# A change to a kernel

A Trainium2 kernel in raw Bass. Each change is traced through the code before it is run; then its result is given, and at the end why.

## The inputs

From the reference program:

~~~python
kernel_name = 'mk_gnn_resnorm_d1_gnn_r8_a1ea8f'
_drawn_inputs = setup_inputs
def setup_inputs(seed: int=0):
    np.random.seed(seed)
    _w = jnp.asarray
    def _rec_inputs():
        import jax
        import jax.numpy as jnp
        _gk = jax.random.key(seed)
        x = -0.0003713 + 1 * jax.random.normal(jax.random.fold_in(_gk, 1), (6250, 256), jnp.float32)
        src = jax.random.randint(jax.random.fold_in(_gk, 2), (100000,), 0, 6250, jnp.int32)
        dst = jnp.minimum((6250 * jax.random.uniform(jax.random.fold_in(_gk, 3), (100000,)) ** 2.0).astype(jnp.int32), 49999)
        _o = jnp.argsort(dst, stable=True)
        src = src[_o]
        dst = dst[_o]
        return (x, src, dst)
    x, src, dst = _rec_inputs()
    def _L0_gnn_setup():
        import jax, jax.numpy as jnp
        import numpy as np
        N_NODES = 6250
        N_EDGES = 100000
        D_IN = 256
        D_HID = 256
        D_OUT = 256
        key = jax.random.key(seed)
        k_x, k_e, k_w1, k_wm = jax.random.split(key, 4)
        input_matrix = jax.random.normal(k_x, (N_NODES, D_IN), dtype=jnp.float32)
        adjacency_coo_matrix = jax.random.randint(k_e, (2, N_EDGES), 0, N_NODES, dtype=jnp.int32)
        fc_w = jax.random.normal(k_w1, (D_IN, D_HID), dtype=jnp.float32) * (1.0 / np.sqrt(D_IN))
        fc_b = jnp.zeros((D_HID,), dtype=jnp.float32)
        lim = np.sqrt(6.0 / (D_IN + D_HID + D_OUT)).astype(np.float32)
        weights_matrix = jax.random.uniform(k_wm, (D_IN + D_HID, D_OUT), dtype=jnp.float32, minval=-lim, maxval=lim)
        return {'input_matrix': input_matrix, 'adjacency_coo_matrix': adjacency_coo_matrix, 'fc_w': fc_w, 'fc_b': fc_b, 'weights_matrix': weights_matrix}
    _L0_gnn_all = _L0_gnn_setup()
    _L0_gnn_in = {k: v for k, v in _L0_gnn_all.items() if k in ('fc_w', 'fc_b', 'weights_matrix')}
    del _L0_gnn_all
    return {'x': x, 'src': src, 'dst': dst, 'L0_gnn_fc_w': _L0_gnn_in['fc_w'], 'L0_gnn_fc_b': _L0_gnn_in['fc_b'], 'L0_gnn_weights_matrix': _L0_gnn_in['weights_matrix']}
def setup_inputs(seed=0):
    import zlib
    import numpy as np
    out = dict(_drawn_inputs(seed))
    spreads = {'L0_gnn_fc_b': (0.0, 0.1)}
    factors = {}
    for name, (base, spread) in spreads.items():
        noise = np.random.default_rng([zlib.crc32(name.encode()), seed]).standard_normal(out[name].shape)
        drawn = base * np.exp(spread * noise) if base else spread * noise
        out[name] = jnp.asarray(drawn.astype(out[name].dtype))
    for name, factor in factors.items():
        out[name] = (out[name] * factor).astype(out[name].dtype)
    return out
~~~

## The kernel

This version passes the check below. Parts that the changes do not touch are left out, as marked.

~~~python
from contextlib import ExitStack
import concourse.bass as bass
from concourse import mybir
ALU = mybir.AluOpType
ACT = mybir.ActivationFunctionType
F32 = mybir.dt.float32
BF16 = mybir.dt.bfloat16
I32 = mybir.dt.int32
P = 128
D = 256
DC = D // P
NODES = 6250
NP = 125
NT = NODES // NP
SPREAD = 112
EDGES = 100000
EC = EDGES // NP
LOGW = 10
W = 1 << LOGW
LOGN = LOGW + 7
HALF = W // 2
DST_BITS = 13
MARK = 0x20000000
PAD_KEY = float(2.0 ** 127)
BELOW = P // 2 * (W - EC)
STEP_RUNS = ([range(n, n + 1) for n in range(LOGW - 4)] + [range(n, n + 3) for n in (LOGW - 4, LOGW - 1)]
             + [range(n, n + 1) for n in range(LOGW + 2, LOGW + 6)])
SEG0 = MARK >> DST_BITS
ROUNDS = -(-EDGES // P)
HR = 17
BODIES = ROUNDS // (2 * HR)
GROUPS_OF_ROUNDS = [range(0, 4), range(4, 8), range(8, 12), range(12, 15), range(15, HR)]
FIX0 = P * ROUNDS
ZERO_ROW = FIX0 + P
TABLE = ZERO_ROW + 1
ROUNDER = float(3 << 22)
HG = 5
GROUPS = NT // HG
AHEAD = NT - 2 * BODIES
LOOPED = 6
NORM_AFTER = [[], [], [0], [1, 2], [3, 4]]
EPS = 1e-5
C_ID, C_TRI, C_IOTA, C_SIGN, C_ROW, C_ONE = 0, P, 2 * P, 3 * P, 3 * P + 8, 4 * P
C_ALL = 5 * P
def build(nc, x, src, dst, fc_w, fc_b, wm, consts, out):
    assert NP * NT == NODES and NP * EC == EDGES and 2 * HR * BODIES == ROUNDS and EC <= W
    ctx = ExitStack()
    with ctx:
        def sb(name, shape, dt):
            return ctx.enter_context(nc.sbuf_tensor(name, shape, dt))
        def ps(name, shape):
            return ctx.enter_context(nc.psum_tensor(name, shape, F32))
        def sem(name):
            return ctx.enter_context(nc.semaphore(name))
        keys_dram = nc.dram_tensor("sorted_keys", [P * W], F32).ap()
        h_dram = nc.dram_tensor("h_rows", [NODES, D], F32).ap()
        table = nc.dram_tensor("running_max", [TABLE, D], F32).ap()
        table_rounds = table[0:FIX0, :].rearrange("(p c) f -> p c f", c=ROUNDS)
        base = sb("base", [P, NT * D], F32)
        cst = sb("cst", [P, C_ALL], F32)
# ... lines 61 to 65 left out
        ring = sb("ring", [P, 2 * HR, D], F32)
        runmax = sb("runmax", [P, 2 * HR, D], F32)
# ... lines 68 to 71 left out
        node_p = sb("node_p", [P, ROUNDS], BF16)
        node_i = sb("node_i", [P, ROUNDS], BF16)
        nbr_now = sb("nbr_now", [P, 2, HR], I32)
        same_now = sb("same_now", [P, 2, HR], F32)
        iota = sb("iota", [P, P], BF16)
        hot_p = sb("hot_p", [P, 2, HR, P], BF16)
        hot_i = sb("hot_i", [P, 2, HR, NT], BF16)
        col = sb("col", [P, 16], F32)
        first_at = sb("first_at", [P, 1], I32)
        node_at = sb("node_at", [P, NT], I32)
        stats = sb("stats", [P, 2, HG, 6], F32)
        mv = sb("mv", [P, 2, HG, 2], F32)
        std = sb("std", [P, NT], F32)
        rstd = sb("rstd", [P, NT], F32)
# ... lines 86 to 90 left out
        flat = ring[:, :, :].rearrange("p a b -> p (a b)")
# ... lines 92 to 94 left out
        upper_half = flat[:, 3 * W + HALF:4 * W]
        src_in = flat[:, 4 * W:4 * W + EC].bitcast(I32)
        dst_in = flat[:, 5 * W:5 * W + EC].bitcast(I32)
# ... lines 98 to 102 left out
        hg = [runmax[:, (2 + s) * HG:(3 + s) * HG, :] for s in range(2)]
        first_rows = ring[:, 20, :]
        fix_rows = ring[:, 21, :]
        cnt, incl, last, first, e_p, s_p, t_a, t_b = (
            flat[:, 27 * D + n * 64:27 * D + n * 64 + NT] for n in range(8))
        agg = [ring[:, s * HG:(s + 1) * HG, :] for s in range(2)]
        tp = ps("tp", [P, W])
        bp = ps("bp", [P, W])
        xt_ps = ps("xt_ps", [P, 2, 512])
        mm_ps = ps("mm_ps", [P, 2, 512])
        cnt_ps = tp[:, 0:NT]
        off_ps = tp[:, HALF:HALF + 1]
        z_ps = bp[:, 0:D]
        wrow_ps = bp[:, HALF:HALF + P]
        carry_ps = xt_ps[:, 0, 0:D]
        y_ps = [mm_ps[:, 0, 0:D], mm_ps[:, 1, 0:D], bp[:, 0:D], bp[:, HALF:HALF + D], tp[:, 0:D]]
        ident = cst[:, C_ID:C_ID + P]
        tri = cst[:, C_TRI:C_TRI + P]
        ones = cst[:, C_ONE:C_ONE + P]
        L_FIRST, CONT, WHOLE, CARRY_ON, OFF = range(5)
        s_edges = sem("edges_loaded")
        s_consts = sem("consts_loaded")
        s_weights = sem("weights_loaded")
        s_x = [sem(f"x_loaded_{s}") for s in range(2)]
# ... lines 127 to 133 left out
        s_run = [sem(f"sort_steps_half_{h}") for h in range(2)]
        s_signed = sem("signed_pieces")
        s_tr = sem("sort_transposes")
# ... lines 137 to 150 left out
        s_rows = [[sem(f"rows_{h}_{g}") for g in range(len(GROUPS_OF_ROUNDS))] for h in range(2)]
        s_acc = sem("rounds_done")
        s_tab = [sem(f"table_stored_{h}") for h in range(2)]
        s_hot = sem("onehots_ready")
        s_hot_free = sem("onehots_free")
        s_cnt = sem("count_steps")
        s_off = sem("offsets_ready")
        s_first = sem("first_rows_loaded")
        s_zt = sem("carry_transposes")
        s_fix = sem("fix_steps")
# ... lines 161 to 172 left out
        s_norm = sem("tiles_normed")
        s_last = sem("last_group_normed")
        s_out = sem("out_stored")
        PARTS = (slice(0, SPREAD), slice(SPREAD, NP))
# ... lines 177 to 180 left out
        SETUP = 4
        PARTED = SETUP + LOGW * (LOGW - 1) // 2 + 1
# ... lines 183 to 187 left out
        def turned_end(k):
            return run_end[k - 1] + (k - LOGW)
        def turned_held(k):
            return (held[k - 1] + k - LOGW) % 2
        def half(h):
            return slice(h * HALF, (h + 1) * HALF)
        state = runmax[:, 2 * HR - 1, :]
        zeros_p, zeros_i = hot_p[:, 0, 0, :], hot_i[:, 0, 0, :]
        FIX_DONE = 6
        CNT_DONE = 19
        SAME_DECODED = 6
        DECODED = 18
        block = ctx.enter_context(nc.Block())
        @block.sync
        def _(sp):
            sp.dma_start(src_in[0:NP, :], src.rearrange("(p c) -> p c", c=EC)).then_inc(s_edges, 16)
            sp.dma_start(dst_in[0:NP, :], dst.rearrange("(p c) -> p c", c=EC)).then_inc(s_edges, 16)
            sp.dma_start(cst[:, :], consts).then_inc(s_consts, 16)
            def load_x(g):
                for part in PARTS:
                    sp.dma_start(xg[g % 2][part, :, :], x_tiles[part, g * HG:(g + 1) * HG, :]).then_inc(s_x[g % 2], 16)
# ... lines 209 to 224 left out
            def load_x_again(n, slot):
                sp.dma_start(x_again[0:NP, slot, :], x_rows[:, bass.ds(n * D, D)]).then_inc(s_x_again[slot], 16)
# ... lines 227 to 235 left out
            sp.dma_start(srt[:, 0:2 * HR + 1], chunks[:, 0:2 * HR + 1]).then_inc(s_srt_start, 16)
            sp.dma_start(srt[:, 2 * HR + 1:ROUNDS], chunks[:, 2 * HR + 1:]).then_inc(s_srt, 16)
            ends = keys_dram[BELOW - 1 + ROUNDS:BELOW - 1 + ROUNDS + P * ROUNDS].rearrange("(p c) -> p c", c=ROUNDS)
            sp.dma_start(srt[:, ROUNDS:ROUNDS + 1], ends[:, 0:1], allow_slow_non_contiguous=True).then_inc(s_srt, 16)
            with sp.Fori(0, BODIES) as i:
                for h in range(2):
                    sp.wait_ge(s_b_turned, AHEAD + 2 * i + h - 1)
                    load_x_again(AHEAD + 2 * i + h, h)
                    for rounds in GROUPS_OF_ROUNDS:
                        a, e = rounds.start, rounds.stop
                        sp.wait_ge(s_acc, 1 + 2 * HR * i + HR * h + e)
                        sp.dma_start(table_rounds[:, bass.ds(2 * HR * i + HR * h + a, e - a), :],
                                     runmax[:, h * HR + a:h * HR + e, :]).then_inc(s_tab[h], 16)
            sp.wait_ge(s_fix, FIX_DONE)
            sp.dma_start(table[FIX0:FIX0 + P, :], fix_rows).then_inc(s_fix_st, 16)
            def store(g):
                for part in PARTS:
                    sp.dma_start(out_rows[part, bass.ds(g * HG * D, HG * D)],
                                 base[part, bass.ds(g * HG * D, HG * D)]).then_inc(s_out, 16)
            with sp.Fori(0, GROUPS - 1) as g:
                sp.wait_ge(s_norm, g * HG + HG)
                store(g)
            sp.wait_ge(s_last, HG)
            store(GROUPS - 1)
            sp.wait_ge(s_out, 32 * GROUPS)
            for s in range(2):
                sp.wait_ge(s_h_st[s], 32 * (GROUPS // 2))
        @block.gpsimd
        def _(pool):
            pool.wait_ge(s_consts, 16)
            pool.wait_ge(s_weights, 64)
            for c in range(DC):
                diag = w_cat[:, c, D + c * P:D + (c + 1) * P]
                pool.tensor_tensor(diag, diag, ident, ALU.add)
            pool.tensor_copy(iota[:, :], cst[:, C_IOTA:C_IOTA + P])
            pool.memset(eps[:, :], EPS).then_inc(s_wcat, 1)
            for s in range(2):
                pool.wait_ge(s_h_st[s], 32 * (GROUPS // 2))
            with pool.Fori(0, BODIES) as i:
                for h in range(2):
                    pool.wait_ge(s_staged, 2 * i + h + 1)
                    pool.sem_inc(s_pool, 1)
                    for g, rounds in enumerate(GROUPS_OF_ROUNDS):
                        for r in rounds:
                            pool.indirect_dma_start(
                                ring[:, h * HR + r, :], None, h_dram,
                                bass.IndirectOffsetOnAxis(ap=nbr_now[:, h, r:r + 1], axis=0)).then_inc(s_rows[h][g], 16)
            for h in range(2):
                pool.wait_ge(s_tab[h], 16 + 16 * len(GROUPS_OF_ROUNDS) * BODIES)
            pool.indirect_dma_start(first_rows, None, table[0:FIX0, :],
                                    bass.IndirectOffsetOnAxis(ap=first_at[:, :], axis=0)).then_inc(s_first, 16)
            pool.wait_ge(s_cnt, CNT_DONE)
            pool.wait_ge(s_fix_st, 16)
            for t in range(NT):
                if t >= 2 * HG:
                    pool.wait_ge(s_at, t - 2 * HG + 1)
                pool.indirect_dma_start(agg[t // HG % 2][:, t % HG, :], None, table,
                                        bass.IndirectOffsetOnAxis(ap=node_at[:, t:t + 1], axis=0)).then_inc(s_agg[t % (2 * HG)], 16)
        def turn_x(pe, rows, slot):
            for c in range(DC):
                ins = pe.transpose(xt_ps[:, slot, c * P:c * P + NP], rows[0:NP, c * P:(c + 1) * P], ident[0:NP, 0:NP])
            return ins
        def h_products(pe, g, s):
            def turn(j):
                slot = (s * HG + j) % 2
                if j == 0:
                    pe.wait_ge(s_x[s], 16 * (g - s) + 32)
                pe.wait_ge(s_xt_c, g * HG + j + 1)
                turn_x(pe, xg[s][:, j, :], slot).then_inc(s_xt_t, 1)
# ... lines 305 to 316 left out
        def copy_turned(act, turned, copied, n, slot):
            act.wait_ge(turned, n + 1)
            act.copy(xt[:, slot, :, 0:NP],
                     xt_ps[:, slot, 0:D].rearrange("p (c n) -> p c n", c=DC)[:, :, 0:NP]).then_inc(copied, 1)
# ... lines 321 to 330 left out
        def level_base(k, per_level):
            return per_level * (k - LOGW - 1)
        def pairs(buf, d):
            v = buf.rearrange("p (a two d) -> p a two d", two=2, d=d)
            return v[:, :, 0, :], v[:, :, 1, :]
        @block.tensor
        def _(pe):
# ... lines 338 to 343 left out
            for k in range(LOGW + 1, LOGN + 1):
                for n, b in enumerate((4, 5, 6, 7, 0, 1, 2, 3)):
                    if n % 2 == 0:
                        pe.wait_ge(s_signed, level_base(k, 4) + n // 2 + 1)
                    ins = pe.transpose(tp[:, b * P:(b + 1) * P], signed[:, b * P:(b + 1) * P], ident)
                    if n % 4 == 3:
                        ins.then_inc(s_tr, 1)
                for n, b in enumerate((4, 5, 6, 7, 0, 1, 2, 3)):
                    if n % 4 == 0:
                        pe.wait_ge(s_run[b // 4], turned_end(k))
                    ins = pe.transpose(bp[:, b * P:(b + 1) * P], keys[turned_held(k)][:, b * P:(b + 1) * P], ident)
                    if n % 4 == 3:
                        ins.then_inc(s_tr, 1)
                g = LOOPED + k - LOGW - 1
                if g < GROUPS:
                    h_products(pe, g, g % 2)
            def turn_base(n, slot):
                pe.wait_ge(s_x_again[slot], 8 * (n - slot) + 16)
                pe.wait_ge(s_b_copied, n + 1)
                turn_x(pe, x_again[:, slot, :], slot).then_inc(s_b_turned, 1)
            def product_base(n, slot):
                pe.wait_ge(s_b_copied, n + 3)
                pe.wait_ge(s_base, n + 1)
                for c in range(DC):
                    ins = pe.matmul(mm_ps[0:NP, slot, 0:D], xt[:, slot, c, 0:NP], w_cat[:, c, D:2 * D],
                                    start=(c == 0), stop=(c == DC - 1))
                ins.then_inc(s_b_mm, 1)
# ... lines 371 to 378 left out
            with pe.Fori(0, BODIES) as i:
                for h in range(2):
                    turn_base(AHEAD + 2 * i + h, h)
                    pe.wait_ge(s_hot, 2 * i + h + 1)
                    for r in range(HR):
                        ins = pe.matmul(cnt_ps, hot_p[:, h, r, :], hot_i[:, h, r, :], start=False, stop=False,
                                        skip_group_check=True)
                    ins.then_inc(s_hot_free, 1)
                    product_base(AHEAD + 2 * i + h, h)
            pe.wait_ge(s_acc, 1 + ROUNDS)
            for c in range(DC):
                ins = pe.transpose(z_ps[:, c * P:(c + 1) * P], state[:, c * P:(c + 1) * P], ident)
            ins.then_inc(s_zt, 1)
            pe.wait_ge(s_fix, 5)
            for c in range(DC):
                ins = pe.transpose(carry_ps[:, c * P:(c + 1) * P], carry_t[:, c, 0:P], ident)
            ins.then_inc(s_zt, 1)
            pe.wait_ge(s_cnt, 2)
            pe.matmul(off_ps, tri, incl[:, NT - 1:NT], start=True, stop=True).then_inc(s_off, 1)
            def turn(g, s, j):
                slot = (s * HG + j) % 2
                pe.wait_ge(s_agg[s * HG + j], 8 * (g - s) + 16)
                pe.wait_ge(s_at_c, g * HG + j + 1)
                for c in range(DC):
                    ins = pe.transpose(xt_ps[:, slot, c * P:(c + 1) * P], agg[s][:, j, c * P:(c + 1) * P], ident)
                ins.then_inc(s_at, 1)
# ... lines 405 to 414 left out
            def tail_group(g, s, more=True):
                for j in range(HG):
                    if j + 1 < HG:
                        turn(g, s, j + 1)
                    elif more:
                        turn(g + 1, 1 - s, 0)
                    product(g, s, j)
# ... lines 422 to 427 left out
        def _(act):
# ... lines 429 to 438 left out
            for k in range(LOGW + 1, LOGN + 1):
                for n, h in enumerate((1, 0)):
                    act.wait_ge(s_run[h], run_end[k - 1])
                    for q in (2 * h, 2 * h + 1):
                        cols = slice(q * W // 4, (q + 1) * W // 4)
                        act.mul(signed[:, cols], keys[held[k - 1]][:, cols],
                                cst[:, C_SIGN + k - LOGW:C_SIGN + k - LOGW + 1]).then_inc(s_signed, 1)
                    act.wait_ge(s_tr, level_base(k, 4) + n + 1)
                    act.copy(upper[:, h * HALF // 2:(h + 1) * HALF // 2].rearrange("p (a d) -> p a d", d=1 << (k - LOGW - 1)),
                             pairs(tp[:, half(h)], 1 << (k - LOGW - 1))[1]).then_inc(s_up, 1)
                act.wait_ge(s_tr, level_base(k, 4) + 3)
                act.copy(upper_half, bp[:, half(1)]).then_inc(s_up, 1)
                g = LOOPED + k - LOGW - 1
                if g < GROUPS:
                    h_evacuate(act, g, g % 2)
            def stage_neighbours(h, t):
                return act.copy(nbr_now[:, h, :], nbr[:, bass.ds(t, HR)])
            def stage_same(h, t):
                return act.copy(same_now[:, h, :], same[:, bass.ds(t, HR)])
            def base_tile(n, slot):
                copy_turned(act, s_b_turned, s_b_copied, n, slot)
                act.wait_ge(s_b_mm, n + 1)
                act.copy(base[0:NP, bass.ds(n * D, D)], mm_ps[0:NP, slot, 0:D]).then_inc(s_base, 1)
# ... lines 462 to 477 left out
            def deviation(g, s):
                act.wait_ge(s_var, g + 1)
                act.activation(std[0:NP, bass.ds(g * HG, HG)], mv[0:NP, s, :, 1], ACT.Sqrt,
                               bias=eps[0:NP, :]).then_inc(s_std, 1)
            def normalise(n, scaled=None):
                if scaled is not None:
                    act.wait_ge(s_scale, scaled)
                y = base[0:NP, bass.ds(n * D, D)]
                act.activation(y, y, ACT.Identity, bias=shift[0:NP, bass.ds(n, 1)],
                               scale=rstd[0:NP, bass.ds(n, 1)]).then_inc(s_norm, 1)
            def tail_group(g, s, warm):
                for j in range(HG):
                    copy_turned(act, s_at, s_at_c, g * HG + j, (s * HG + j) % 2)
                    if j == 3 and warm > 0:
                        deviation(g - 1, 1 - s)
                    if warm > 1:
                        for r in NORM_AFTER[j]:
                            normalise((g - 2) * HG + r, g - 1 if r == 0 else None)
# ... lines 496 to 498 left out
                tail_group(2 * b, 0, 2)
                tail_group(2 * b + 1, 1, 2)
            for n in range(NT - 2 * HG, NT - HG):
                if n == NT - HG - 2:
                    deviation(GROUPS - 1, 1)
                normalise(n, GROUPS - 1 if n == NT - 2 * HG else None)
        @block.vector
        def _(dve):
            dve.sem_inc(s_sum, HG)
            dve.memset(state, 0.0).then_inc(s_acc, 1)
            dve.memset(keys[1], PAD_KEY)
            dve.memset(keys[0][:, EC:W], PAD_KEY).then_inc(s_sort, 1)
            dve.wait_ge(s_sort, 1)
            dve.wait_ge(s_edges, 32)
            dve.tensor_scalar(key_bits[0:NP, 0:EC], src_in[0:NP, :], DST_BITS, MARK, ALU.logical_shift_left,
                              ALU.bitwise_or).then_inc(s_sort, 1)
            dve.wait_ge(s_sort, 2)
            dve.tensor_tensor(key_bits[0:NP, 0:EC], key_bits[0:NP, 0:EC], dst_in[0:NP, :], ALU.bitwise_or).then_inc(s_sort, 1)
            dve.wait_ge(s_sort, 3)
            dve.wait_ge(s_consts, 16)
            dve.tensor_scalar(keys[0][:, 0:EC], keys[1][:, 0:EC], cst[:, C_SIGN:C_SIGN + 1], None, ALU.mult).then_inc(s_sort, 1)
            def exchange(low, high, out_low, out_high):
                dve.tensor_tensor(out_low, low, high, ALU.min)
                return dve.tensor_tensor(out_high, low, high, ALU.max)
            def used(d):
                return -(-EC // (2 * d)) * 2 * d
# ... lines 525 to 542 left out
            def half_step(k, h, n):
# ... lines 544 to 555 left out
                if n == LOGW - 1:
                    dve.wait_ge(s_up, level_base(k + 1, 3) + 2 - h)
                    low = pairs(tp[:, cols], d)[0]
                    high = upper[:, h * HALF // 2:(h + 1) * HALF // 2].rearrange("p (a d) -> p a d", d=d)
                else:
                    low, high = pairs(keys[now][:, cols], d)
                exchange(low, high, *pairs(keys[1 - now][:, cols], d)).then_inc(s_run[h], 1)
            for k in range(LOGW, LOGN + 1):
                if k > LOGW:
                    dve.wait_ge(s_up, level_base(k, 3) + 3)
                    dve.wait_ge(s_tr, level_base(k, 4) + 4)
                    out = keys[1 - turned_held(k)]
                    dve.tensor_tensor(out[:, half(1)], bp[:, half(0)], upper_half, ALU.max).then_inc(s_run[1], 1)
                    dve.tensor_tensor(out[:, half(0)], bp[:, half(0)], upper_half, ALU.min).then_inc(s_run[0], 1)
                n_steps = LOGW - 1 + (k + 1 - LOGW if k < LOGN else 0)
                for run in STEP_RUNS:
                    for h in (1, 0):
                        for n in run:
                            if n < n_steps:
                                half_step(k, h, n)
            def linked(semaphore, start=0):
                count = start
                def link(ins):
                    nonlocal count
                    count += 1
                    ins.then_inc(semaphore, 1)
                    dve.wait_ge(semaphore, count)
                return link
# ... lines 584 to 601 left out
                                   accum_out=col[:, L_FIRST:L_FIRST + 1]))
            link(dve.tensor_scalar(col[:, WHOLE:WHOLE + 1], col[:, L_FIRST:L_FIRST + 1], float(ROUNDS), None, ALU.is_equal))
            link(dve.tensor_tensor(col[:, CARRY_ON:CARRY_ON + 1], col[:, WHOLE:WHOLE + 1], col[:, CONT:CONT + 1], ALU.mult))
            link(dve.tensor_tensor(first_at[:, :], col[:, L_FIRST:L_FIRST + 1], cst[:, C_ROW:C_ROW + 1], ALU.add))
            link(dve.memset(hot_p[:, 0, 0, :], 0.0))
            link(dve.memset(hot_i[:, 0, 0, :], 0.0))
            fix = linked(s_fix)
            fix(dve.tensor_scalar(w_diag[:, :], ident, col[:, CARRY_ON:CARRY_ON + 1], None, ALU.mult))
            fix(dve.memset(carry_t[:, :, 0:1], 0.0))
            dve.wait_ge(s_zt, 1)
            fix(dve.tensor_copy(w_row[:, :], wrow_ps))
            dve.wait_ge(s_wcat, 1)
            dve.wait_ge(s_same, 2)
            with dve.Fori(0, BODIES) as i:
                for h in range(2):
                    t0 = 2 * HR * i + HR * h
                    dve.wait_ge(s_tab[h], 16 * len(GROUPS_OF_ROUNDS) * i + 16)
                    for g, rounds in enumerate(GROUPS_OF_ROUNDS):
                        if g == 0:
                            dve.wait_ge(s_hot_free, 2 * i + h + 1)
                            dve.tensor_tensor(hot_p[:, h, :, :], iota[:, :].unsqueeze(1).to_broadcast([P, HR, P]),
                                              node_p[:, bass.ds(t0, HR)].unsqueeze(2).to_broadcast([P, HR, P]), ALU.is_equal)
                            dve.tensor_tensor(hot_i[:, h, :, :], iota[:, 0:NT].unsqueeze(1).to_broadcast([P, HR, NT]),
                                              node_i[:, bass.ds(t0, HR)].unsqueeze(2).to_broadcast([P, HR, NT]),
                                              ALU.is_equal).then_inc(s_hot, 1)
                        dve.wait_ge(s_rows[h][g], 16 * len(rounds) * i + 16 * len(rounds))
                        for r in rounds:
                            dve.wait_ge(s_acc, t0 + r + 1)
                            slot = h * HR + r
                            dve.scalar_tensor_tensor(out=runmax[:, slot, :], in0=runmax[:, slot - 1 if slot else 2 * HR - 1, :],
                                                     scalar=same_now[:, h, r:r + 1], in1=ring[:, slot, :],
                                                     op0=ALU.mult, op1=ALU.max).then_inc(s_acc, 1)
            dve.wait_ge(s_zt, 2)
            for c in range(DC):
                fix(dve.tensor_tensor_scan(carry_t[:, c, 1:P + 1], w_row[:, :], z_ps[:, c * P:(c + 1) * P], 0.0, ALU.mult, ALU.max))
            link = linked(s_cnt)
            dve.wait_ge(s_hot_free, 2 + 2 * BODIES)
            link(dve.tensor_copy(cnt, cnt_ps))
            link(dve.tensor_tensor_scan(incl, ones[:, 0:NT], cnt, 0.0, ALU.mult, ALU.add))
            dve.wait_ge(s_off, 1)
            link(dve.tensor_copy(col[:, OFF:OFF + 1], off_ps))
            link(dve.tensor_scalar(last, incl, col[:, OFF:OFF + 1], -1.0, ALU.add, ALU.add))
            link(dve.tensor_tensor(first, last, cnt, ALU.subtract))
            middle = (ROUNDS - 1) / 2.0
            link(dve.tensor_scalar(e_p, last, 1.0 / ROUNDS, -middle / ROUNDS, ALU.mult, ALU.add))
            link(dve.tensor_scalar(e_p, e_p, ROUNDER, None, ALU.add))
            link(dve.tensor_scalar(e_p, e_p, -ROUNDER, None, ALU.add))
            link(dve.tensor_scalar(s_p, first, 1.0 / ROUNDS, (1 - middle) / ROUNDS, ALU.mult, ALU.add))
            link(dve.tensor_scalar(s_p, s_p, ROUNDER, None, ALU.add))
            link(dve.tensor_scalar(s_p, s_p, -ROUNDER, None, ALU.add))
            link(dve.tensor_tensor(t_a, e_p, s_p, ALU.not_equal))
            link(dve.tensor_tensor(t_b, e_p, last, ALU.subtract))
            link(dve.scalar_tensor_tensor(out=t_b, in0=t_b, scalar=float(FIX0), in1=t_a, op0=ALU.add, op1=ALU.mult))
            link(dve.tensor_tensor(last, last, t_b, ALU.add))
            link(dve.tensor_scalar(t_a, cnt, 0.0, None, ALU.is_equal))
            link(dve.tensor_scalar(t_b, last, -1.0, float(ZERO_ROW), ALU.mult, ALU.add))
            link(dve.tensor_tensor(t_b, t_b, t_a, ALU.mult))
            link(dve.tensor_tensor(node_at[:, :], last, t_b, ALU.add))
            dve.wait_ge(s_zt, 3)
            dve.wait_ge(s_first, 16)
            dve.scalar_tensor_tensor(out=fix_rows, in0=carry_ps, scalar=col[:, CONT:CONT + 1], in1=first_rows,
                                     op0=ALU.mult, op1=ALU.max).then_inc(s_fix, 1)
            def scales(g, s):
                cols = bass.ds(g * HG, HG)
                dve.wait_ge(s_std, g + 1)
                dve.reciprocal(rstd[0:NP, cols], std[0:NP, cols]).then_inc(s_rstd, 1)
                dve.wait_ge(s_rstd, g + 1)
                dve.scalar_tensor_tensor(out=shift[0:NP, cols], in0=mv[0:NP, s, :, 0], scalar=-1.0,
                                         in1=rstd[0:NP, cols], op0=ALU.mult, op1=ALU.mult).then_inc(s_scale, 1)
            def tail_group(g, s, warm):
                def add(j):
                    n = g * HG + j
                    dve.wait_ge(s_y, n + 1)
                    y = base[0:NP, bass.ds(n * D, D)]
                    dve.tensor_tensor(y, y_ps[j][0:NP, :], y, ALU.add).then_inc(s_sum, 1)
                def statistics(j):
                    n = g * HG + j
                    dve.wait_ge(s_sum, n + HG + 1)
                    dve.sem_inc(s_seen, 1)
                    dve.bn_stats(stats[0:NP, s, j, :], base[0:NP, bass.ds(n * D, D)]).then_inc(s_stat, 1)
                if isinstance(g, int) and g == 0:
                    dve.wait_ge(s_base, 2 + NT)
                add(0)
                for j in range(HG):
                    if j + 1 < HG:
                        add(j + 1)
                    statistics(j)
                    if warm and j == 3:
                        scales(g - 1, 1 - s)
                dve.wait_ge(s_stat, g * HG + HG)
                dve.sem_inc(s_seen, 1)
                for j in range(HG):
                    ins = dve.bn_aggr(mv[0:NP, s, j, :], stats[0:NP, s, j, :])
                ins.then_inc(s_var, 1)
            tail_group(0, 0, False)
            tail_group(1, 1, True)
            with dve.Fori(1, GROUPS // 2) as b:
                tail_group(2 * b, 0, True)
                tail_group(2 * b + 1, 1, True)
            scales(GROUPS - 1, 1)
            dve.wait_ge(s_scale, GROUPS)
            for n in range(NT - HG, NT):
                y = base[0:NP, n * D:(n + 1) * D]
                dve.tensor_scalar(y, y, rstd[0:NP, n:n + 1], shift[0:NP, n:n + 1], ALU.mult, ALU.add).then_inc(s_last, 1)
def kernel(x, src, dst, L0_gnn_fc_w, L0_gnn_fc_b, L0_gnn_weights_matrix):
    import numpy as np
    import concourse.bacc as bacc
    from concourse.bass_utils import run_bass_kernel_spmd
    p = np.arange(P)
    consts = np.zeros((P, C_ALL), np.float32)
    consts[:, C_ID:C_ID + P] = np.eye(P)
    consts[:, C_TRI:C_TRI + P] = p[:, None] < p[None, :]
    consts[:, C_IOTA:C_IOTA + P] = p[None, :]
    down = [(p >> n) & 1 for n in range(8)]
    for n in range(8):
        consts[:, C_SIGN + n] = 1 - 2 * (down[n] if n == 0 else down[n] ^ down[n - 1])
    consts[:, C_ROW] = p * ROUNDS - 1
    consts[:, C_ONE:C_ONE + P] = 1
    given = {"x": x, "src": src, "dst": dst, "fc_w": L0_gnn_fc_w, "fc_b": L0_gnn_fc_b,
             "wm": L0_gnn_weights_matrix, "consts": consts}
    nc = bacc.Bacc("TRN2", target_bir_lowering=False, num_devices=1)
    arrays, args = {}, []
    for name, a in given.items():
        a = np.ascontiguousarray(a)
        arrays[f"in_{name}"] = a
        args.append(nc.dram_tensor(f"in_{name}", a.shape, mybir.dt.from_np(a.dtype), kind="ExternalInput").ap())
    out = nc.dram_tensor("out_y", (NODES, D), F32, kind="ExternalOutput").ap()
    build(nc, *args, out)
    return run_bass_kernel_spmd(nc, [arrays], core_ids=[0]).results[0]["out_y"]
~~~

## The check

Each version is built for the chip and then run in the instruction-level simulator with its race detector on. The run must end, and the outputs must be finite and agree with the reference within bounds. A version can fail by a data race, a semaphore race, a deadlock, NaN or inf, wrong values, a read of memory that it has not written, or a refusal by the build. The simulator fills memory that was never written with NaN and refuses most reads of bytes that still belong to an earlier tile. The race detector takes semaphore waits and drains, with what follows from them, as order. Queue order serves between TensorE's matmuls and transposes, except in the row-tile case below; on another engine it does not order a compute instruction's write after an earlier compute instruction's read, whatever the distance. It also counts as data races, when nothing orders them, two engines on one PSUM bank and 32-partition quadrant, reads included; two matmuls from different row tiles of one tiling mode into one bank and quadrant; and two Pool instructions in which different Q7 cores both read or both write the same 16 partitions, the cores being counted from each operand's start partition. A wait on an engine's compute instruction covers its earlier compute instructions. Most reads of SBUF or PSUM bytes last written under another tensor's name are refused, padding included.

## Change 1, to the kernel above

~~~diff
--- before.py
+++ after.py
@@ -79,6 +79,7 @@
         col = sb("col", [P, 16], F32)
         first_at = sb("first_at", [P, 1], I32)
         node_at = sb("node_at", [P, NT], I32)
+        node_math = sb("node_math", [P, 8, NT], F32)
         stats = sb("stats", [P, 2, HG, 6], F32)
         mv = sb("mv", [P, 2, HG, 2], F32)
         std = sb("std", [P, NT], F32)
@@ -103,8 +104,9 @@
         hg = [runmax[:, (2 + s) * HG:(3 + s) * HG, :] for s in range(2)]
         first_rows = ring[:, 20, :]
         fix_rows = ring[:, 21, :]
+        late_rows = ring[:, 22, :]
         cnt, incl, last, first, e_p, s_p, t_a, t_b = (
-            flat[:, 27 * D + n * 64:27 * D + n * 64 + NT] for n in range(8))
+            node_math[:, n, :] for n in range(8))
         agg = [ring[:, s * HG:(s + 1) * HG, :] for s in range(2)]
         tp = ps("tp", [P, W])
         bp = ps("bp", [P, W])
@@ -119,8 +121,10 @@
         ident = cst[:, C_ID:C_ID + P]
         tri = cst[:, C_TRI:C_TRI + P]
         ones = cst[:, C_ONE:C_ONE + P]
-        L_FIRST, CONT, WHOLE, CARRY_ON, OFF = range(5)
-        s_edges = sem("edges_loaded")
+        LATE = len(GROUPS_OF_ROUNDS[-1])
+        L_FIRST, CONT, WHOLE, CARRY_ON, OFF, EARLY, ENDS_AT = range(7)
+        s_src = sem("src_loaded")
+        s_dst = sem("dst_loaded")
         s_consts = sem("consts_loaded")
         s_weights = sem("weights_loaded")
         s_x = [sem(f"x_loaded_{s}") for s in range(2)]
@@ -151,6 +155,7 @@
         s_rows = [[sem(f"rows_{h}_{g}") for g in range(len(GROUPS_OF_ROUNDS))] for h in range(2)]
         s_acc = sem("rounds_done")
         s_tab = [sem(f"table_stored_{h}") for h in range(2)]
+        s_tab_end = [sem(f"last_group_stored_{h}") for h in range(2)]
         s_hot = sem("onehots_ready")
         s_hot_free = sem("onehots_free")
         s_cnt = sem("count_steps")
@@ -193,15 +198,16 @@
             return slice(h * HALF, (h + 1) * HALF)
         state = runmax[:, 2 * HR - 1, :]
         zeros_p, zeros_i = hot_p[:, 0, 0, :], hot_i[:, 0, 0, :]
-        FIX_DONE = 6
+        CARRIED = 5 + LATE
+        FIX_DONE = CARRIED + 2
         CNT_DONE = 19
         SAME_DECODED = 6
-        DECODED = 18
+        DECODED = 19 + LATE
         block = ctx.enter_context(nc.Block())
         @block.sync
         def _(sp):
-            sp.dma_start(src_in[0:NP, :], src.rearrange("(p c) -> p c", c=EC)).then_inc(s_edges, 16)
-            sp.dma_start(dst_in[0:NP, :], dst.rearrange("(p c) -> p c", c=EC)).then_inc(s_edges, 16)
+            sp.dma_start(src_in[0:NP, :], src.rearrange("(p c) -> p c", c=EC)).then_inc(s_src, 16)
+            sp.dma_start(dst_in[0:NP, :], dst.rearrange("(p c) -> p c", c=EC)).then_inc(s_dst, 16)
             sp.dma_start(cst[:, :], consts).then_inc(s_consts, 16)
             def load_x(g):
                 for part in PARTS:
@@ -243,9 +249,10 @@
                     load_x_again(AHEAD + 2 * i + h, h)
                     for rounds in GROUPS_OF_ROUNDS:
                         a, e = rounds.start, rounds.stop
+                        stored = s_tab[h] if e < HR else s_tab_end[h]
                         sp.wait_ge(s_acc, 1 + 2 * HR * i + HR * h + e)
                         sp.dma_start(table_rounds[:, bass.ds(2 * HR * i + HR * h + a, e - a), :],
-                                     runmax[:, h * HR + a:h * HR + e, :]).then_inc(s_tab[h], 16)
+                                     runmax[:, h * HR + a:h * HR + e, :]).then_inc(stored, 16)
             sp.wait_ge(s_fix, FIX_DONE)
             sp.dma_start(table[FIX0:FIX0 + P, :], fix_rows).then_inc(s_fix_st, 16)
             def store(g):
@@ -255,7 +262,8 @@
             with sp.Fori(0, GROUPS - 1) as g:
                 sp.wait_ge(s_norm, g * HG + HG)
                 store(g)
-            sp.wait_ge(s_last, HG)
+            sp.wait_ge(s_last, HG - 2)
+            sp.wait_ge(s_norm, NT - HG + 2)
             store(GROUPS - 1)
             sp.wait_ge(s_out, 32 * GROUPS)
             for s in range(2):
@@ -281,9 +289,11 @@
                                 ring[:, h * HR + r, :], None, h_dram,
                                 bass.IndirectOffsetOnAxis(ap=nbr_now[:, h, r:r + 1], axis=0)).then_inc(s_rows[h][g], 16)
             for h in range(2):
-                pool.wait_ge(s_tab[h], 16 + 16 * len(GROUPS_OF_ROUNDS) * BODIES)
+                pool.wait_ge(s_tab[h], 16 + 16 * (len(GROUPS_OF_ROUNDS) - 1) * BODIES)
+            pool.wait_ge(s_tab_end[0], 16 + 16 * BODIES)
             pool.indirect_dma_start(first_rows, None, table[0:FIX0, :],
                                     bass.IndirectOffsetOnAxis(ap=first_at[:, :], axis=0)).then_inc(s_first, 16)
+            pool.wait_ge(s_tab_end[1], 16 + 16 * BODIES)
             pool.wait_ge(s_cnt, CNT_DONE)
             pool.wait_ge(s_fix_st, 16)
             for t in range(NT):
@@ -344,7 +354,7 @@
             for k in range(LOGW + 1, LOGN + 1):
                 for n, b in enumerate((4, 5, 6, 7, 0, 1, 2, 3)):
                     if n % 2 == 0:
-                        pe.wait_ge(s_signed, level_base(k, 4) + n // 2 + 1)
+                        pe.wait_ge(s_signed, level_base(k, 5) + n // 2 + 1)
                     ins = pe.transpose(tp[:, b * P:(b + 1) * P], signed[:, b * P:(b + 1) * P], ident)
                     if n % 4 == 3:
                         ins.then_inc(s_tr, 1)
@@ -352,7 +362,7 @@
                     if n % 4 == 0:
                         pe.wait_ge(s_run[b // 4], turned_end(k))
                     ins = pe.transpose(bp[:, b * P:(b + 1) * P], keys[turned_held(k)][:, b * P:(b + 1) * P], ident)
-                    if n % 4 == 3:
+                    if n in (3, 5, 7):
                         ins.then_inc(s_tr, 1)
                 g = LOOPED + k - LOGW - 1
                 if g < GROUPS:
@@ -385,16 +395,16 @@
                                         skip_group_check=True)
                     ins.then_inc(s_hot_free, 1)
                     product_base(AHEAD + 2 * i + h, h)
+            pe.wait_ge(s_cnt, 2)
+            pe.matmul(off_ps, tri, incl[:, NT - 1:NT], start=True, stop=True).then_inc(s_off, 1)
             pe.wait_ge(s_acc, 1 + ROUNDS)
             for c in range(DC):
                 ins = pe.transpose(z_ps[:, c * P:(c + 1) * P], state[:, c * P:(c + 1) * P], ident)
             ins.then_inc(s_zt, 1)
-            pe.wait_ge(s_fix, 5)
+            pe.wait_ge(s_fix, CARRIED)
             for c in range(DC):
                 ins = pe.transpose(carry_ps[:, c * P:(c + 1) * P], carry_t[:, c, 0:P], ident)
             ins.then_inc(s_zt, 1)
-            pe.wait_ge(s_cnt, 2)
-            pe.matmul(off_ps, tri, incl[:, NT - 1:NT], start=True, stop=True).then_inc(s_off, 1)
             def turn(g, s, j):
                 slot = (s * HG + j) % 2
                 pe.wait_ge(s_agg[s * HG + j], 8 * (g - s) + 16)
@@ -443,10 +453,10 @@
                         cols = slice(q * W // 4, (q + 1) * W // 4)
                         act.mul(signed[:, cols], keys[held[k - 1]][:, cols],
                                 cst[:, C_SIGN + k - LOGW:C_SIGN + k - LOGW + 1]).then_inc(s_signed, 1)
-                    act.wait_ge(s_tr, level_base(k, 4) + n + 1)
+                    act.wait_ge(s_tr, level_base(k, 5) + n + 1)
                     act.copy(upper[:, h * HALF // 2:(h + 1) * HALF // 2].rearrange("p (a d) -> p a d", d=1 << (k - LOGW - 1)),
                              pairs(tp[:, half(h)], 1 << (k - LOGW - 1))[1]).then_inc(s_up, 1)
-                act.wait_ge(s_tr, level_base(k, 4) + 3)
+                act.wait_ge(s_tr, level_base(k, 5) + 3)
                 act.copy(upper_half, bp[:, half(1)]).then_inc(s_up, 1)
                 g = LOOPED + k - LOGW - 1
                 if g < GROUPS:
@@ -499,20 +509,25 @@
                 tail_group(2 * b, 0, 2)
                 tail_group(2 * b + 1, 1, 2)
             for n in range(NT - 2 * HG, NT - HG):
-                if n == NT - HG - 2:
+                if n == NT - HG - 3:
                     deviation(GROUPS - 1, 1)
                 normalise(n, GROUPS - 1 if n == NT - 2 * HG else None)
+            normalise(NT - 2, GROUPS)
+            normalise(NT - 1)
         @block.vector
         def _(dve):
             dve.sem_inc(s_sum, HG)
+            for h in range(2):
+                dve.sem_inc(s_tab_end[h], 16)
             dve.memset(state, 0.0).then_inc(s_acc, 1)
             dve.memset(keys[1], PAD_KEY)
             dve.memset(keys[0][:, EC:W], PAD_KEY).then_inc(s_sort, 1)
             dve.wait_ge(s_sort, 1)
-            dve.wait_ge(s_edges, 32)
+            dve.wait_ge(s_src, 16)
             dve.tensor_scalar(key_bits[0:NP, 0:EC], src_in[0:NP, :], DST_BITS, MARK, ALU.logical_shift_left,
                               ALU.bitwise_or).then_inc(s_sort, 1)
             dve.wait_ge(s_sort, 2)
+            dve.wait_ge(s_dst, 16)
             dve.tensor_tensor(key_bits[0:NP, 0:EC], key_bits[0:NP, 0:EC], dst_in[0:NP, :], ALU.bitwise_or).then_inc(s_sort, 1)
             dve.wait_ge(s_sort, 3)
             dve.wait_ge(s_consts, 16)
@@ -563,10 +578,14 @@
             for k in range(LOGW, LOGN + 1):
                 if k > LOGW:
                     dve.wait_ge(s_up, level_base(k, 3) + 3)
-                    dve.wait_ge(s_tr, level_base(k, 4) + 4)
                     out = keys[1 - turned_held(k)]
-                    dve.tensor_tensor(out[:, half(1)], bp[:, half(0)], upper_half, ALU.max).then_inc(s_run[1], 1)
-                    dve.tensor_tensor(out[:, half(0)], bp[:, half(0)], upper_half, ALU.min).then_inc(s_run[0], 1)
+                    for q in range(2):
+                        dve.wait_ge(s_tr, level_base(k, 5) + 4 + q)
+                        a, e = q * HALF // 2, (q + 1) * HALF // 2
+                        high = dve.tensor_tensor(out[:, HALF + a:HALF + e], bp[:, a:e], upper_half[:, a:e], ALU.max)
+                        low = dve.tensor_tensor(out[:, a:e], bp[:, a:e], upper_half[:, a:e], ALU.min)
+                    high.then_inc(s_run[1], 1)
+                    low.then_inc(s_run[0], 1)
                 n_steps = LOGW - 1 + (k + 1 - LOGW if k < LOGN else 0)
                 for run in STEP_RUNS:
                     for h in (1, 0):
@@ -602,7 +621,11 @@
                                    accum_out=col[:, L_FIRST:L_FIRST + 1]))
             link(dve.tensor_scalar(col[:, WHOLE:WHOLE + 1], col[:, L_FIRST:L_FIRST + 1], float(ROUNDS), None, ALU.is_equal))
             link(dve.tensor_tensor(col[:, CARRY_ON:CARRY_ON + 1], col[:, WHOLE:WHOLE + 1], col[:, CONT:CONT + 1], ALU.mult))
-            link(dve.tensor_tensor(first_at[:, :], col[:, L_FIRST:L_FIRST + 1], cst[:, C_ROW:C_ROW + 1], ALU.add))
+            link(dve.tensor_scalar(col[:, EARLY:EARLY + 1], col[:, L_FIRST:L_FIRST + 1], float(ROUNDS - LATE), None, ALU.min))
+            link(dve.tensor_tensor(first_at[:, :], col[:, EARLY:EARLY + 1], cst[:, C_ROW:C_ROW + 1], ALU.add))
+            for n in range(LATE):
+                link(dve.tensor_scalar(col[:, ENDS_AT + n:ENDS_AT + n + 1], col[:, L_FIRST:L_FIRST + 1],
+                                       float(ROUNDS - LATE + n + 1), None, ALU.is_equal))
             link(dve.memset(hot_p[:, 0, 0, :], 0.0))
             link(dve.memset(hot_i[:, 0, 0, :], 0.0))
             fix = linked(s_fix)
@@ -610,57 +633,74 @@
             fix(dve.memset(carry_t[:, :, 0:1], 0.0))
             dve.wait_ge(s_zt, 1)
             fix(dve.tensor_copy(w_row[:, :], wrow_ps))
+            def node_rows():
+                link = linked(s_cnt)
+                dve.wait_ge(s_hot_free, 2 + 2 * BODIES)
+                link(dve.tensor_copy(cnt, cnt_ps))
+                link(dve.tensor_tensor_scan(incl, ones[:, 0:NT], cnt, 0.0, ALU.mult, ALU.add))
+                dve.wait_ge(s_off, 1)
+                link(dve.tensor_copy(col[:, OFF:OFF + 1], off_ps))
+                link(dve.tensor_scalar(last, incl, col[:, OFF:OFF + 1], -1.0, ALU.add, ALU.add))
+                link(dve.tensor_tensor(first, last, cnt, ALU.subtract))
+                middle = (ROUNDS - 1) / 2.0
+                link(dve.tensor_scalar(e_p, last, 1.0 / ROUNDS, -middle / ROUNDS, ALU.mult, ALU.add))
+                link(dve.tensor_scalar(e_p, e_p, ROUNDER, None, ALU.add))
+                link(dve.tensor_scalar(e_p, e_p, -ROUNDER, None, ALU.add))
+                link(dve.tensor_scalar(s_p, first, 1.0 / ROUNDS, (1 - middle) / ROUNDS, ALU.mult, ALU.add))
+                link(dve.tensor_scalar(s_p, s_p, ROUNDER, None, ALU.add))
+                link(dve.tensor_scalar(s_p, s_p, -ROUNDER, None, ALU.add))
+                link(dve.tensor_tensor(t_a, e_p, s_p, ALU.not_equal))
+                link(dve.tensor_tensor(t_b, e_p, last, ALU.subtract))
+                link(dve.scalar_tensor_tensor(out=t_b, in0=t_b, scalar=float(FIX0), in1=t_a, op0=ALU.add, op1=ALU.mult))
+                link(dve.tensor_tensor(last, last, t_b, ALU.add))
+                link(dve.tensor_scalar(t_a, cnt, 0.0, None, ALU.is_equal))
+                link(dve.tensor_scalar(t_b, last, -1.0, float(ZERO_ROW), ALU.mult, ALU.add))
+                link(dve.tensor_tensor(t_b, t_b, t_a, ALU.mult))
+                link(dve.tensor_tensor(node_at[:, :], last, t_b, ALU.add))
             dve.wait_ge(s_wcat, 1)
             dve.wait_ge(s_same, 2)
-            with dve.Fori(0, BODIES) as i:
+            def half_of_rounds(i, h):
+                t0 = 2 * HR * i + HR * h
+                dve.wait_ge(s_tab[h], 16 * (len(GROUPS_OF_ROUNDS) - 1) * i + 16)
+                dve.wait_ge(s_tab_end[h], 16 * i + 16)
+                for g, rounds in enumerate(GROUPS_OF_ROUNDS):
+                    if isinstance(i, int) and h == 1 and g == 1:
+                        node_rows()
+                    if g == 0:
+                        dve.wait_ge(s_hot_free, 2 * i + h + 1)
+                        dve.tensor_tensor(hot_p[:, h, :, :], iota[:, :].unsqueeze(1).to_broadcast([P, HR, P]),
+                                          node_p[:, bass.ds(t0, HR)].unsqueeze(2).to_broadcast([P, HR, P]), ALU.is_equal)
+                        dve.tensor_tensor(hot_i[:, h, :, :], iota[:, 0:NT].unsqueeze(1).to_broadcast([P, HR, NT]),
+                                          node_i[:, bass.ds(t0, HR)].unsqueeze(2).to_broadcast([P, HR, NT]),
+                                          ALU.is_equal).then_inc(s_hot, 1)
+                    dve.wait_ge(s_rows[h][g], 16 * len(rounds) * i + 16 * len(rounds))
+                    for r in rounds:
+                        dve.wait_ge(s_acc, t0 + r + 1)
+                        slot = h * HR + r
+                        dve.scalar_tensor_tensor(out=runmax[:, slot, :], in0=runmax[:, slot - 1 if slot else 2 * HR - 1, :],
+                                                 scalar=same_now[:, h, r:r + 1], in1=ring[:, slot, :],
+                                                 op0=ALU.mult, op1=ALU.max).then_inc(s_acc, 1)
+            with dve.Fori(0, BODIES - 1) as i:
                 for h in range(2):
-                    t0 = 2 * HR * i + HR * h
-                    dve.wait_ge(s_tab[h], 16 * len(GROUPS_OF_ROUNDS) * i + 16)
-                    for g, rounds in enumerate(GROUPS_OF_ROUNDS):
-                        if g == 0:
-                            dve.wait_ge(s_hot_free, 2 * i + h + 1)
-                            dve.tensor_tensor(hot_p[:, h, :, :], iota[:, :].unsqueeze(1).to_broadcast([P, HR, P]),
-                                              node_p[:, bass.ds(t0, HR)].unsqueeze(2).to_broadcast([P, HR, P]), ALU.is_equal)
-                            dve.tensor_tensor(hot_i[:, h, :, :], iota[:, 0:NT].unsqueeze(1).to_broadcast([P, HR, NT]),
-                                              node_i[:, bass.ds(t0, HR)].unsqueeze(2).to_broadcast([P, HR, NT]),
-                                              ALU.is_equal).then_inc(s_hot, 1)
-                        dve.wait_ge(s_rows[h][g], 16 * len(rounds) * i + 16 * len(rounds))
-                        for r in rounds:
-                            dve.wait_ge(s_acc, t0 + r + 1)
-                            slot = h * HR + r
-                            dve.scalar_tensor_tensor(out=runmax[:, slot, :], in0=runmax[:, slot - 1 if slot else 2 * HR - 1, :],
-                                                     scalar=same_now[:, h, r:r + 1], in1=ring[:, slot, :],
-                                                     op0=ALU.mult, op1=ALU.max).then_inc(s_acc, 1)
+                    half_of_rounds(i, h)
+            for h in range(2):
+                half_of_rounds(BODIES - 1, h)
+            for n in range(LATE):
+                rows = runmax[:, 2 * HR - LATE + n, :]
+                ends_here = col[:, ENDS_AT + n:ENDS_AT + n + 1]
+                if n == 0:
+                    fix(dve.tensor_scalar(late_rows, rows, ends_here, None, ALU.mult))
+                else:
+                    fix(dve.scalar_tensor_tensor(out=late_rows, in0=rows, scalar=ends_here, in1=late_rows,
+                                                 op0=ALU.mult, op1=ALU.max))
             dve.wait_ge(s_zt, 2)
             for c in range(DC):
                 fix(dve.tensor_tensor_scan(carry_t[:, c, 1:P + 1], w_row[:, :], z_ps[:, c * P:(c + 1) * P], 0.0, ALU.mult, ALU.max))
-            link = linked(s_cnt)
-            dve.wait_ge(s_hot_free, 2 + 2 * BODIES)
-            link(dve.tensor_copy(cnt, cnt_ps))
-            link(dve.tensor_tensor_scan(incl, ones[:, 0:NT], cnt, 0.0, ALU.mult, ALU.add))
-            dve.wait_ge(s_off, 1)
-            link(dve.tensor_copy(col[:, OFF:OFF + 1], off_ps))
-            link(dve.tensor_scalar(last, incl, col[:, OFF:OFF + 1], -1.0, ALU.add, ALU.add))
-            link(dve.tensor_tensor(first, last, cnt, ALU.subtract))
-            middle = (ROUNDS - 1) / 2.0
-            link(dve.tensor_scalar(e_p, last, 1.0 / ROUNDS, -middle / ROUNDS, ALU.mult, ALU.add))
-            link(dve.tensor_scalar(e_p, e_p, ROUNDER, None, ALU.add))
-            link(dve.tensor_scalar(e_p, e_p, -ROUNDER, None, ALU.add))
-            link(dve.tensor_scalar(s_p, first, 1.0 / ROUNDS, (1 - middle) / ROUNDS, ALU.mult, ALU.add))
-            link(dve.tensor_scalar(s_p, s_p, ROUNDER, None, ALU.add))
-            link(dve.tensor_scalar(s_p, s_p, -ROUNDER, None, ALU.add))
-            link(dve.tensor_tensor(t_a, e_p, s_p, ALU.not_equal))
-            link(dve.tensor_tensor(t_b, e_p, last, ALU.subtract))
-            link(dve.scalar_tensor_tensor(out=t_b, in0=t_b, scalar=float(FIX0), in1=t_a, op0=ALU.add, op1=ALU.mult))
-            link(dve.tensor_tensor(last, last, t_b, ALU.add))
-            link(dve.tensor_scalar(t_a, cnt, 0.0, None, ALU.is_equal))
-            link(dve.tensor_scalar(t_b, last, -1.0, float(ZERO_ROW), ALU.mult, ALU.add))
-            link(dve.tensor_tensor(t_b, t_b, t_a, ALU.mult))
-            link(dve.tensor_tensor(node_at[:, :], last, t_b, ALU.add))
             dve.wait_ge(s_zt, 3)
+            fix(dve.scalar_tensor_tensor(out=late_rows, in0=carry_ps, scalar=col[:, CONT:CONT + 1], in1=late_rows,
+                                         op0=ALU.mult, op1=ALU.max))
             dve.wait_ge(s_first, 16)
-            dve.scalar_tensor_tensor(out=fix_rows, in0=carry_ps, scalar=col[:, CONT:CONT + 1], in1=first_rows,
-                                     op0=ALU.mult, op1=ALU.max).then_inc(s_fix, 1)
+            dve.tensor_tensor(fix_rows, late_rows, first_rows, ALU.max).then_inc(s_fix, 1)
             def scales(g, s):
                 cols = bass.ds(g * HG, HG)
                 dve.wait_ge(s_std, g + 1)
@@ -668,7 +708,7 @@
                 dve.wait_ge(s_rstd, g + 1)
                 dve.scalar_tensor_tensor(out=shift[0:NP, cols], in0=mv[0:NP, s, :, 0], scalar=-1.0,
                                          in1=rstd[0:NP, cols], op0=ALU.mult, op1=ALU.mult).then_inc(s_scale, 1)
-            def tail_group(g, s, warm):
+            def tail_group(g, s, scales_at=3):
                 def add(j):
                     n = g * HG + j
                     dve.wait_ge(s_y, n + 1)
@@ -686,21 +726,23 @@
                     if j + 1 < HG:
                         add(j + 1)
                     statistics(j)
-                    if warm and j == 3:
+                    if j == scales_at:
                         scales(g - 1, 1 - s)
                 dve.wait_ge(s_stat, g * HG + HG)
                 dve.sem_inc(s_seen, 1)
                 for j in range(HG):
                     ins = dve.bn_aggr(mv[0:NP, s, j, :], stats[0:NP, s, j, :])
                 ins.then_inc(s_var, 1)
-            tail_group(0, 0, False)
-            tail_group(1, 1, True)
-            with dve.Fori(1, GROUPS // 2) as b:
-                tail_group(2 * b, 0, True)
-                tail_group(2 * b + 1, 1, True)
+            tail_group(0, 0, scales_at=None)
+            tail_group(1, 1)
+            with dve.Fori(1, GROUPS // 2 - 1) as b:
+                tail_group(2 * b, 0)
+                tail_group(2 * b + 1, 1)
+            tail_group(GROUPS - 2, 0)
+            tail_group(GROUPS - 1, 1, scales_at=1)
             scales(GROUPS - 1, 1)
             dve.wait_ge(s_scale, GROUPS)
-            for n in range(NT - HG, NT):
+            for n in range(NT - HG, NT - 2):
                 y = base[0:NP, n * D:(n + 1) * D]
                 dve.tensor_scalar(y, y, rstd[0:NP, n:n + 1], shift[0:NP, n:n + 1], ALU.mult, ALU.add).then_inc(s_last, 1)
 def kernel(x, src, dst, L0_gnn_fc_w, L0_gnn_fc_b, L0_gnn_weights_matrix):
~~~

### Trace

1. Hunks in order, no judgement.
 - New SBUF `node_math` [P, 8, NT]; `cnt`…`t_b` move there from `ring`. `late_rows = ring[:, 22, :]`.
 - `LATE`, and `col` columns `EARLY`, `ENDS_AT`. `s_edges` splits into `s_src`, `s_dst`. New `s_tab_end[h]`.
 - `CARRIED`, `FIX_DONE`, `DECODED` renumbered.
 - SP: the last group's store goes to `s_tab_end[h]`; the final output store waits on `s_last` and `s_norm`.
 - Pool: the first-row gather no longer waits for `s_tab_end[1]`.
 - PE sort levels: the `s_signed` wait takes `level_base(k, 5)`; `bp` increments `s_tr` at n in (3, 5, 7). The `off_ps` matmul moves earlier.
 - ACT: `s_tr` waits take `level_base(k, 5)`; two more tiles are normalised there.
 - DVE: turned step in two quarters; extra `col` links; `node_rows()` moved into the last half; last body peeled; `late_rows` computed; tail loop peeled.

2. Shapes. ROUNDS = ceil(100000/128) = 782, 2·HR = 34, BODIES = 23. LATE = len(range(15, 17)) = 2, so `ENDS_AT + n` is 6 and 7, inside `col`'s 16. `node_math` adds 8·50·4 = 1600 bytes per partition. The total cannot be formed because several allocations are left out.

3. Edge loads. The shift waits `s_src` 16 and reads only `src_in`; the OR waits `s_dst` 16 before reading `dst_in`. One DMA stands behind each semaphore, so 16 means landed. Any unseen use of `s_edges` cannot be judged.

4. Sort-level counters, `s_tr` first. `level_base(k, p)` is p·(k − 11). PE per level increments at n = 3, 7 of the `tp` loop (2), then at n = 3, 5, 7 of the `bp` loop (3): five. ACT waits base+1, +2, +3; DVE waits base+4 and +5. At n = 5 blocks b = 0, 1 (columns 0–255) are done, which is what q = 0 reads (`a, e` = 0, 256). With 5 per level these agree.

5. The other changed counter: `pe.wait_ge(s_signed, level_base(k, 5) + n // 2 + 1)`. Who increments `s_signed`? ACT only in print: `for n, h in enumerate((1, 0))`, `for q in (2 * h, 2 * h + 1)`, each `act.mul(...).then_inc(s_signed, 1)`. That is 2·2 = 4 per level, and the diff does not add a fifth. Is 4 right without an unseen one? The version before waited `level_base(k, 4) + n // 2 + 1`, exactly one count per quarter.

6. Trip k = 11. The base is 0 either way. PE waits 1, 2, 3, 4; ACT supplies 1, 2, then waits `s_tr` 1 (PE's n = 3), supplies 3, 4. The level completes: `s_signed` = 4, `s_tr` = 5.

7. Trip k = 12. The base is now 5. PE n = 0 waits `s_signed` ≥ 6, n = 2 waits ≥ 7, n = 4 waits ≥ 8, n = 6 waits ≥ 9. ACT, h = 1: two multiplies bring `s_signed` to 5 and 6. It then executes `act.wait_ge(s_tr, level_base(k, 5) + n + 1)` = 5 + 0 + 1 = 6.
 PE n = 0 passes at 6 and turns blocks 4 and 5. At n = 2 PE waits for 7. The increment of `s_tr` to 6 sits at n = 3, behind that wait. The seventh `s_signed` is ACT's h = 0, q = 0 multiply, behind ACT's wait for `s_tr` 6.
 PE waits for ACT and ACT waits for PE: a closed cycle.

8. Can anything else break it? `s_tr` stands at 5 after k = 11 by step 6, and the next increment in PE order is that n = 3 transpose. `h_evacuate` and `h_products` are partly left out; for k = 11 they run with g = 6. Nothing printed lets them feed `s_signed`, and the earlier exact 4-per-level count would have let PE read `signed` early had they done so. Even with the cycle ignored, n = 6 would want 9 where eight increments exist by the end of k = 12, and k = 17 would want 34 of 28. DVE then blocks too, on `s_up` for k = 12. The wait is unmeetable on every schedule.

9. Remaining places, as if the sort completed. Decode links: one `EARLY` plus two `ENDS_AT` make 18 + 3 = 21 = `19 + LATE`. `s_fix`: three early, two late rows (5), two scans (7 = `CARRIED`), carry (8), final (9 = `FIX_DONE`). `node_rows` has 19 links = `CNT_DONE`.

10. `late_rows`. n = 0 reads `runmax` slot 32, round 15, covered by the wait `s_acc` ≥ t0 + 17 before round 16. n = 1 reads slot 33, round 16; the preceding `fix` wait on the n = 0 instruction covers round 16, since a wait on an engine's compute instruction covers its earlier compute instructions. Ring row 22 was last read at round 5, covered by the same waits. Values: `L_FIRST` 781 selects slot 32, 782 selects slot 33, and a capped gather adds only an earlier running maximum of the same segment.

11. `first_rows` gather while the last h = 1 group is still being stored. Rows named have c ≤ 779 because `EARLY` ≤ 780; the outstanding store writes c = 780, 781. Earlier end-group stores of h = 1 are ordered through DVE's `s_tab_end[1]` wait, then `s_acc`, SP and `s_tab[1]`. Whether the detector takes the gather's named rows or its whole range is not settled by the Trainium skill; this remains a possible second fault only.

12. `node_rows` in the last half: `s_hot_free` 48 needs the final one-hot matmuls, issued after this half's g = 0 one-hots. `off_ps` goes to `tp`'s second bank, `cnt_ps` is in the first, already copied at `s_cnt` 1. PE reaches `off_ps` after `product_base(49)`, whose ACT partner is in unseen lines. No printed line closes a cycle there.

13. Output tail. DVE normalises tiles 45–47 (`s_last` 3 = HG − 2), ACT 48 and 49 after `s_scale` 10. `s_norm` totals 40 + 2... ACT's NT − 2·HG to NT − HG span ends at 45 tiles, plus two = 47 = `NT - HG + 2`; the 40 just written is corrected to 45.

14. Weighing. The `s_signed` mismatch is certain and is met in the second cross-partition level, long before the gather of step 11 or the tail. Values before it are unaffected, and a wait that nothing can meet is neither a race nor a wrong number. The forecast is that PE and ACT stop at k = 12, each on the other's semaphore: a deadlock.

Verdict before the run: it deadlocks (chance of passing: 3 in 100).

### Result

The version failed with a data race.

~~~text
PsumBankConflict: PSUM bank conflict (core 0): DVE READ(bp) and the earlier PE WRITE(bp) both use PSUM bank 2, partitions 0-31, and nothing orders them: the earlier instruction is PE instruction #166 and engine DVE is only synchronized with PE instructions through #164.
Prior Instruction I-859 :  PE Matmult out=[dt.float32@bp_set+384:[[1024, 128], [1, 128]]] in=[dt.float32@cst_set:[[640, 128], [1, 128]], dt.float32@ring_set+384:[[8704, 128], [1, 128]]] start_tensor_calc=True stop_tensor_calc=True is_transpose=True tile_size=(128, 128) tile_position=(0, 0)  update:S[sort_transposes]++1
Current Instruction I-2360 : DVE TensorTensor wait:S[sort_transposes]>=4 out=[dt.float32@ring_set+1536:[[8704, 128], [1, 256]]] in=[dt.float32@bp_set:[[1024, 128], [1, 256]], dt.float32@ring_set+3584:[[8704, 128], [1, 256]]] op=AluOpType.max 
~~~

## Trying a fix

DVE's `TensorTensor` reads `bp` columns 0–255 after `S[sort_transposes]>=4`, so this is k = 11, q = 0. PE's write at `bp_set+384` is block b = 3, n = 7, instruction #166, which carries the fifth increment; the fourth, at n = 5, orders DVE only through #164. A bank holds 512 fp32 columns, so blocks 0 to 3 share bank 2: disjoint columns still conflict. `dve.wait_ge(s_tr, level_base(k, 5) + 4 + q)` set this off; step 4 checked columns and overlooked the bank. DVE must await the bank's last transpose; moving blocks elsewhere would need another free bank. Separately, ACT supplies four `s_signed` increments per level while PE's base became five, the deadlock of step 7. It needs the same edit round: base 4.

~~~diff
--- before.py
+++ after.py
@@ -355,5 +355,5 @@
                 for n, b in enumerate((4, 5, 6, 7, 0, 1, 2, 3)):
                     if n % 2 == 0:
-                        pe.wait_ge(s_signed, level_base(k, 5) + n // 2 + 1)
+                        pe.wait_ge(s_signed, level_base(k, 4) + n // 2 + 1)
                     ins = pe.transpose(tp[:, b * P:(b + 1) * P], signed[:, b * P:(b + 1) * P], ident)
                     if n % 4 == 3:
@@ -581,5 +581,5 @@
                     out = keys[1 - turned_held(k)]
                     for q in range(2):
-                        dve.wait_ge(s_tr, level_base(k, 5) + 4 + q)
+                        dve.wait_ge(s_tr, level_base(k, 5) + 5)
                         a, e = q * HALF // 2, (q + 1) * HALF // 2
                         high = dve.tensor_tensor(out[:, HALF + a:HALF + e], bp[:, a:e], upper_half[:, a:e], ALU.max)
~~~

Count 5 comes with n = 7, so every transpose into bank 2 precedes both quarter reads; the quarters and their `s_run` counts stay. The `s_signed` waits again match ACT's 4 per level, so k = 12 can proceed. No space is added. What remains is whatever the early stop hid: the `first_rows` gather beside the last store, a left-out wait on `s_tr`, or ACT's left-out order around `node_rows`. The printed counts agree, so a pass is more likely than not. Chance of passing: 72 in 100.

The patched version passed the check.

The pass confirms that no bank conflict and no deadlock remain in the simulator; the patched version was not run on a chip. The new wait cures the race. It gives up the overlap of the first quarter with the transposes at n = 6 and 7, so no printed wait now separates the two quarters, and the increment at n = 5 only counts towards the 5 that both await. The `s_signed` hunk was not tested alone.

## Why change 1 failed

The deciding rule is stated in the check and by the Trainium skill's PSUM page: two engines are kept apart by bank and quadrant, not by address. Before the change `if n % 4 == 3` and the single wait for `level_base(k, 4) + 4` protected these lines.

On trn2 the fault is real where the two accesses overlap in time: the page reports a TensorE write beside a VectorE read of one bank and quadrant as `PSUM_COLLISION`, with mostly wrong data read, even at disjoint columns.

The trace in hindsight. Step 4 counts rightly but stops short: "columns 0–255) are done, which is what q = 0 reads … With 5 per level these agree." It matched counts and columns and never asked what PE does after n = 5. The order `(4, 5, 6, 7, 0, 1, 2, 3)` shows two blocks still to be written into the bank being read.

Step 6 says of k = 11 "The level completes"; its waits can all be met, but the run stopped in that level. Step 14 is false in its forecast that the run ends in a deadlock. The conflict lies one level before the one at which the trace stops the kernel.

The mismatch of steps 5 to 8 stands in print and would block k = 12, but no run showed it, since the race came first. The patched version has `level_base(k, 4)` there and lacks that fault. The gather that step 11 left open stays in the patched version, and the check accepted it.

To carry over. When a wait between two engines that use PSUM is split or loosened so that one of them starts earlier, check which bank and quadrant the other's accesses still to come fall in, reads included, and not only whether the columns read are complete.
